# A change to a kernel

A Trainium2 kernel in raw Bass. Each change is traced through the code before it is run; then its result is given, and at the end why.

## The inputs

From the reference program:

~~~python
kernel_name = 'mk_seq_postln_d1_jaxref_r4_1a4246'
~~~

The reference program's inputs, by name, type and shape:

~~~text
L0_attn_hidden_states: float32 [16, 512, 256]
L0_attn_Wq: float32 [256, 256]
L0_attn_Wk: float32 [256, 256]
L0_attn_Wv: float32 [256, 256]
L0_attn_Wb: float32 [4, 256]
L0_attn_qconv_w: float32 [256, 4]
L0_attn_kconv_w: float32 [256, 4]
L0_attn_vconv_w: float32 [256, 4]
L0_attn_fir_short_w: float32 [4, 64, 3]
L0_attn_fir_long_w: float32 [4, 64, 63]
L0_attn_gate_w1: float32 [512, 288]
L0_attn_gate_b1: float32 [512]
L0_attn_gate_w2: float32 [16, 512]
L0_attn_log_temp: float32 [4]
L0_attn_base_bias: float32 [4, 4]
L0_attn_floor_raw: float32 [4, 4]
L0_attn_onorm_w: float32 [64]
L0_attn_Wo: float32 [256, 256]
L0_ffn_router_w: float32 [256, 8]
L0_ffn_router_b: float32 [8]
L0_ffn_we_gate: float32 [8, 256, 256]
L0_ffn_we_up: float32 [8, 256, 256]
L0_ffn_we_down: float32 [8, 256, 256]
~~~

## The kernel

This version passes the check below. Parts that the changes do not touch are left out, as marked.

~~~python
from contextlib import ExitStack
import concourse.bass as bass
from concourse import mybir
F32 = mybir.dt.float32
F32R = mybir.dt.float32r
BF16 = mybir.dt.bfloat16
U32 = mybir.dt.uint32
I32 = mybir.dt.int32
ALU = mybir.AluOpType
ACT = mybir.ActivationFunctionType
AX = mybir.AxisListType
P = 128
BATCH, SEQ, D = 16, 512, 256
HEADS, DH = 4, 64
TOKENS = BATCH * SEQ
TILES = TOKENS // P
TPB = SEQ // P
CH = D // P
PAIRS = BATCH // 2
PT = 2 * TPB
# ... lines 21 to 26 left out
def need(eng, sem, value):
    if isinstance(value, int) and value <= 0:
        return
    eng.wait_ge(sem, value)
def hold(eng, sem, value):
    need(eng, sem, value)
    if not isinstance(value, int):
        eng.nop(nofuse=True)
# ... lines 35 to 41 left out
def conv_and_fir(nc, t):
    G = BATCH * CH
    HALF = P // 2
    TB, RV, NF, XB, LAG = 8, 4, 3, 4, 4
# ... lines 46 to 53 left out
        def sem(name):
            sems.append(nc.alloc_semaphore(name="A_" + name))
            return sems[-1]
# ... lines 57 to 59 left out
        v_tok = sb("v_tok", [P, 2, TPB, D])
# ... lines 61 to 64 left out
        ident = sb("ident", [P, P])
# ... lines 66 to 69 left out
        place = [0]
# ... lines 71 to 171 left out
                def project(n):
                    s, m = n // CH, n % CH
                    pe.wait_ge(x_in[s % XB], 16 * (s // XB + 1))
                    need(pe, taps, 3 * (n - 1))
                    for c in range(CH):
                        mm = nc.tensor.matmul(ps_x[n % 2][:], wv[:, c, m * P:(m + 1) * P],
                                              x_t[:, s % XB, c, :], start=c == 0, stop=c == CH - 1)
                    mm.then_inc(projected, 1)
# ... lines 180 to 320 left out
NEXP, TOPK = 8, 2
CAP = TOKENS + P
GATE_HID = 512
STATS = 32
LANE = 32
PATHS = 4
HID_CH = GATE_HID // P
BLK = 32
NBLK = P // BLK
UNITS = PT * HEADS
ROW = D + 8
# ... lines 332 to 339 left out
def delta_and_gate(nc, t, keep):
    with ExitStack() as ctx:
# ... lines 342 to 345 left out
        def sem(name):
            return ctx.enter_context(nc.semaphore("B_" + name))
# ... lines 348 to 352 left out
        rw = sb("rw", [P, CH, LANE]); rb = sb("rb", [P, NEXP])
        bias16 = sb("bias16", [P, 16]); floor16 = sb("floor16", [P, 16]); itemp = sb("itemp", [P, HEADS])
        ident = sb("ident", [P, P]); upper = sb("upper", [P, P])
        before = sb("before", [P, P], BF16); ones = sb("ones", [P, P], BF16)
# ... lines 357 to 365 left out
        a_sb, at_t = area[:, 0], area[:, 1]
# ... lines 367 to 371 left out
        v_tok = sb("v_tok", [P, PT, D]); delta = sb("delta", [P, PT, D])
        xg = sb("xg", [P, CH, SEQ])
        sh = sb("sh", [P, 2, TPB, D]); lo = sb("lo", [P, 2, TPB, D]); x1, slot_u = keep["x1"], keep["slot_u"]
        hid = sb("hid", [P, HID_CH, SEQ])
        bnst = sb("bn", [P, PT, PATHS, HEADS, 6]); dm = sb("dm", [P, PT, STATS // 2]); gst = sb("gst", [P, PT, 3, STATS])
# ... lines 377 to 379 left out
        lbn = sb("lbn", [P, PT, 6]); mv = sb("mv", [P, PT, 2]); rstd = sb("rstd", [P, PT]); shift = sb("shift", [P, PT])
        rl = sb("rl", [P, PT, NEXP]); mx8 = sb("mx8", [P, PT, 8]); mi8 = sb("mi8", [P, PT, 8], U32)
        ef = sb("ef", [P, PT * TOPK]); oh = sb("oh", [P, PT * TOPK, NEXP])
        m_bf = sb("m_bf", [P, PT, NEXP], BF16); m_sum = sb("m_sum", [P, NEXP])
        tok2 = sb("tok2", [P, PT]); slot_f = sb("slot_f", [P, PT * TOPK])
        rk = sb("rk", [P, PT, NEXP])
# ... lines 386 to 392 left out
        B2, B3, B4, B5, SM, TR = (ps(n) for n in ("b2", "b3", "b4", "b5", "small", "turn"))
# ... lines 394 to 396 left out
        sl_in = [sem(f"short_long_in{i}") for i in range(2)]; x_in = [sem(f"x_in{i}") for i in range(2)]
        projected, tap3, taps, raw = sem("projected"), sem("tap3"), sem("taps"), sem("silu_done")
        squared, selected, norms_turned = sem("squared"), sem("selected"), sem("norms_turned")
        beta_mm, beta_th, beta_turned, beta_ok = sem("beta_mm"), sem("beta_th"), sem("beta_turned"), sem("beta_ok")
# ... lines 401 to 408 stand in the diff
        r_sx, r_s, r_o, r_out = sem("rec_sx"), sem("rec_s"), sem("rec_o"), sem("rec_out")
        st_dve, st_turned, st_kept = sem("stats_dve"), sem("stats_turned"), sem("stats_kept")
# ... lines 411 to 416 left out
        ln, ln_rt, x1_ok = sem("ln_dve"), sem("ln_rooted"), sem("x1_normed")
        x1_turned, x1_kept, rt_mm = sem("x1_turned"), sem("x1_kept"), sem("router_mm")
        rt, ranked, carried = sem("route_dve"), sem("ranked"), sem("carried")
        w1_high = sem("w1_high")
        rt_kept, rt_turned = sem("routes_kept"), sem("routes_turned")
# ... lines 422 to 425 left out
        SOLVE = 2 * (BLK - 2)
        LN, RT, ST = 8, 13, 10
        tails = (TR, B3)
        top2, m_acc = keep["top2"], keep["m_acc"]
        def hp(h):
            return slice((h % 2) * DH, (h % 2 + 1) * DH)
        with nc.Block() as block:
            @block.sync
            def _(sp):
# ... lines 435 to 474 left out
                def solve_dmas(p):
# ... lines 476 to 479 left out
                    hold(sp, a_out, 64 * (p + 1))
# ... lines 481 to 494 stand in the diff
                    for b in range(2):
                        sp.dma_start(tok("x1_d")[:, bass.ds(i * PT + b * TPB, TPB), :], x1[:, b, :, 0:D]).then_inc(x1_out, 16)
# ... lines 497 to 530 left out
            def _(pool):
# ... lines 532 to 549 left out
                for h, (op, base, mul) in enumerate(((ALU.is_gt, DH, -1), (ALU.is_ge, -DH, 1))):
                    for g in range(4):
                        one = headsel[:, g, 2 * g + h:2 * g + h + 1]
                        pool.affine_select(out=one, in_=one, compare_op=op, fill=0.0, base=base, pattern=[[0, 1]],
                                           channel_multiplier=mul).then_inc(pool_c, 1)
# ... lines 555 to 559 left out
                def mask_blocks(p):
                    pool.wait_ge(z_in, 64 * (p + 1))
                    pool.nop(nofuse=True)
                    pool.affine_select(out=z[:], in_=z[:], compare_op=ALU.is_gt, fill=0.0, base=0,
                                       pattern=[[1, BLK], [-1, BLK]], channel_multiplier=0).then_inc(masked, 1)
                    pool.wait_ge(masked, 2 * p + 1)
# ... lines 566 to 571 stand in the diff
                    v3 = lambda x: x.rearrange("p t (h d) -> p (t h) d", d=DH)
                    pool.wait_ge(sm_dve, 11 * (i + 1))
                    pool.wait_ge(st_dve, ST * (i + 1))
                    need(pool, mixp, 3 * half)
                    pool.tensor_tensor(v3(tmp[:]), v3(v_tok[:, b * TPB:(b + 1) * TPB]), p3(3), ALU.mult).then_inc(mixp, 1)
                    pool.tensor_tensor(v3(sh[:, b]), v3(sh[:, b]), p3(0), ALU.mult).then_inc(mixp, 1)
                    pool.wait_ge(mixp, 3 * half + 2)
                    pool.tensor_tensor(sh[:, b], sh[:, b], tmp[:], ALU.add).then_inc(mixp, 1)
                def scatter(i):
                    pool.wait_ge(rt, RT * (i + 1))
                    pool.nop(nofuse=True)
                    dispatch(pool, t, x1, slot_u, scattered)
                pool.memset(mt[:], 0.0).then_inc(pool_c, 1)
                pool.memset(xf[:], 0.0).then_inc(pool_c, 1)
# ... lines 586 to 597 stand in the diff
                with pool.Fori(1, PAIRS - 1) as i:
                    step(i, True, True)
                step(PAIRS - 1, True, False)
                pool.wait_ge(scattered, 16 * PT * TOPK * (PAIRS - 1))
            @block.tensor
            def _(pe):
                mm = nc.tensor.matmul
# ... lines 605 to 607 left out
                def project(p, g):
                    gg = g % 4
                    b, m = gg // CH, gg % CH
                    w = wk if g < 4 else wq
                    if g == 0:
                        pe.wait_ge(xa_in, 16 * (p + 1))
                    if g < 2:
                        need(pe, gelu_ok, 8 * (p - 1))
                    else:
                        pe.wait_ge(taps, 24 * p + 3 * (g - 1))
                    for c in range(CH):
                        i = mm(X[g % 2][:], w[:, c, m * P:(m + 1) * P], xa[:, c, b * SEQ:(b + 1) * SEQ],
                               start=c == 0, stop=c == CH - 1)
                    i.then_inc(projected, 1)
                def select(p, g):
                    pe.wait_ge(squared, 8 * p + g + 1)
                    for j in range(TPB):
                        i = mm(SM[j * LANE:(j + 1) * LANE, 0:P], headsel[:, g % 4, :], sq[:, g % 2, j * P:(j + 1) * P],
                               start=g % 4 == 0, stop=g % 4 == 3, skip_group_check=True)
# ... lines 627 to 634 stand in the diff
                                i = mm(SM[j * LANE:(j + 1) * LANE, (2 + b) * P:(3 + b) * P], wb[:, c, :],
                                       xa[:, c, b * SEQ + j * P:b * SEQ + (j + 1) * P], start=c == 0, stop=c == CH - 1,
                                       skip_group_check=True)
                    i.then_inc(beta_mm, 1)
                def turn_betas(p):
                    pe.wait_ge(beta_th, p + 1)
                    for b in range(2):
                        i = nc.tensor.transpose(SM[:, (2 + b) * P:(3 + b) * P], th[:, b * P:(b + 1) * P], ident[:])
                    i.then_inc(beta_turned, 1)
                def turn_k(p, j):
                    b, m = j // CH, j % CH
                    for q in range(TPB):
# ... lines 647 to 715 stand in the diff
                    pe.wait_ge(at_kept, 8 * (i + 1))
                    pe.nop(nofuse=True)
# ... lines 718 to 758 left out
                def recur(i, has_prev, has_next):
                    pe.wait_ge(s_zero, i + 1)
                    for s in range(TPB):
# ... lines 762 to 768 left out
                        if s:
                            pe.wait_ge(r_out, 4 * i + s)
                        for c in range(4):
                            b, m = c // 2, c % 2
                            tl = slice((b * TPB + s) * P, (b * TPB + s + 1) * P)
                            w = mm(B4[:, c * P:(c + 1) * P], q_t[:, m, tl], s_bd[:, c, :], start=c == 0, stop=False,
                                   skip_group_check=True)
# ... lines 776 to 781 stand in the diff
                            project_out(i - 1, 0)
                        if has_prev and s == 3:
                            turn_x1(i - 1, 0)
                        pe.wait_ge(r_r, 4 * i + s + 1)
                        for c in range(8):
                            b, h = c // 4, c % 4
                            w = mm(B2[:, c * DH:(c + 1) * DH], mt[:, (b * TPB + s) * HEADS + h, :], r_sb[:, b, h, :],
                                   start=True, stop=True)
# ... lines 790 to 795 stand in the diff
                                b, m = c // 2, c % 2
# ... lines 797 to 806 left out
                def gate(i, b, has_next):
# ... lines 808 to 827 left out
                    elif has_next:
                        pe.wait_ge(at_kept, 8 * (i + 2))
                    else:
                        pe.wait_ge(r_ub, 4 * (i + 1))
                    for c in range(HID_CH):
                        w = mm(B2[c * LANE:(c + 1) * LANE, :], w2[:, c, :], hid[:, c, :], start=True, stop=True)
                    w.then_inc(raw_mm, 1)
                def turn_logits(i, b, has_next):
                    half = 2 * i + b
                    if has_next and b == 0:
                        pe.wait_ge(rn_ok, 2 * (i + 2))
                    hold(pe, raw_kept, half + 1)
                    for j in range(TPB):
                        o = 128 + (b * TPB + j) * 16
                        w = mm(SM[:, o:o + 16], raw_logits[:, b, j * P:(j + 1) * P], sel[:], start=True, stop=True)
                    w.then_inc(logit_mm, 1)
# ... lines 844 to 864 left out
                def turn_x1(i, b):
                    pe.wait_ge(x1_ok, i + 1)
                    for m in range(CH):
                        if b:
                            pe.wait_ge(x1_kept, 4 * i + m + 1)
# ... lines 870 to 872 left out
                def router(i):
                    pe.wait_ge(x1_kept, 4 * (i + 1))
# ... lines 875 to 904 stand in the diff
                    recur(i, has_prev, has_next)
                    if has_next:
                        stage1b(i + 1, i - 1 if has_prev else None)
                    else:
                        router(i - 1)
                        turn_routes(i - 1)
                        rank(i - 1)
                    for b in range(2):
                        gate(i, b, has_next)
                    for b in range(2):
                        turn_logits(i, b, has_next)
                    if has_next:
                        merges(i + 1)
                    turn_mix(i)
                step(0, False, True)
# ... lines 920 to 922 left out
                end = PAIRS - 1
# ... lines 924 to 931 left out
            def _(act):
                A = nc.scalar.activation
# ... lines 934 to 940 left out
                def group_a(p, g):
                    gg = g % 4
                    act.wait_ge(projected, 8 * p + g + 1)
                    need(act, raw, 8 * p + g - 1)
                    need(act, squared, 8 * p + g - 1)
                    A(conv[:, g % 2], X[g % 2][:], ACT.Copy, scale=cw[:, g // 4, gg % CH, 3:4]).then_inc(tap3, 1)
# ... lines 947 to 960 left out
                def root_squares(p, kq):
                    act.wait_ge(selected, 8 * p + 4 * kq + 4)
                    if kq:
                        act.wait_ge(norms_turned, 2 * p + 1)
                    else:
                        need(act, norms_turned, 2 * p)
                    A(nr[:], SM[:, 0:P], ACT.Sqrt, bias=eps6[:, 0:1]).then_inc(rooted, 1)
                def keep_routes(i):
# ... lines 969 to 996 stand in the diff
                    cp = lambda out, in_: A(out, in_, ACT.Copy).then_inc(m_act, 1)
# ... lines 998 to 1017 left out
                def recur(i, has_prev, has_next):
# ... lines 1019 to 1031 stand in the diff
                        if has_prev and s == 3:
                            keep_x1(i - 1, 1)
# ... lines 1034 to 1080 left out
                def keep_x1(i, b):
                    act.wait_ge(wo_mm, 4 * (i + 1))
                    for m in range(CH):
                        act.wait_ge(x1_turned, 4 * i + 2 * b + m + 1)
# ... lines 1085 to 1092 stand in the diff
                def step(i, has_prev, has_next):
                    recur(i, has_prev, has_next)
# ... lines 1095 to 1111 left out
            def _(dve):
# ... lines 1113 to 1133 left out
                def taps_of(p, g):
                    gg = g % 4
                    dve.wait_ge(tap3, 8 * p + g + 1)
                    for k in range(1, TAPS):
                        need(dve, taps, 24 * p + 3 * g + k - 1)
                        V.scalar_tensor_tensor(conv[:, g % 2, k:], X[g % 2][:, :SEQ - k],
                                               cw[:, g // 4, gg % CH, 3 - k:4 - k], conv[:, g % 2, k:],
                                               ALU.mult, ALU.add).then_inc(taps, 1)
# ... lines 1142 to 1148 stand in the diff
                    dve.wait_ge(k_turned, 4 * p + j + 1)
                    rk_ = rn[:, 0].rearrange("p (t h) -> p t h", h=HEADS)[:, b * TPB:(b + 1) * TPB, 2 * m:2 * m + 2]
                    V.tensor_tensor(
# ... lines 1152 to 1183 stand in the diff
                        ts = slice(2 * jj, 2 * jj + 2)
                        dve.wait_ge(a_mm, 8 * p + n_ + 1)
                        if n_ == 0:
                            need(dve, m_pe, 14 * p)
                        V.tensor_tensor(a_sb[:, ts, par::2, :],
# ... lines 1189 to 1205 stand in the diff
                        need(dve, solve, k)
                        V.tensor_tensor(zt[:, 0:left, 0:j], z[:, j + 1:, j:j + 1].to_broadcast([P, left, j]),
                                        z[:, j:j + 1, 0:j].to_broadcast([P, left, j]), ALU.mult).then_inc(solve, 1)
                        dve.wait_ge(solve, k + 1)
                        V.tensor_tensor(z[:, j + 1:, 0:j], z[:, j + 1:, 0:j], zt[:, 0:left, 0:j], ALU.add).then_inc(solve, 1)
                        k += 2
                    dve.wait_ge(solve, SOLVE * (p + 1))
                    V.tensor_copy(zt[:], z[:].rearrange("p i k -> p k i")).then_inc(zt_ok, 1)
                def merge(i, k):
# ... lines 1215 to 1233 left out
                    else:
# ... lines 1235 to 1247 stand in the diff
                    bb = beta[:].rearrange("p (b t) h -> p b t h", t=TPB)
# ... lines 1249 to 1251 left out
                    dve.wait_ge(rn_ok, 2 * (i + 1))
                    for s in range(TPB):
                        dve.wait_ge(r_p, 4 * i + s + 1)
                        V.tensor_tensor(r_sb[:].rearrange("p b h d -> p b (h d)"), vv[:, :, s, :],
                                        B2[:].rearrange("p (b c) -> p b c", b=2), ALU.subtract).then_inc(r_r1, 1)
                        dve.wait_ge(r_r1, 4 * i + s + 1)
                        V.tensor_tensor(r_sb[:], r_sb[:], bb[:, :, s, :].unsqueeze(3).to_broadcast([P, 2, HEADS, DH]),
# ... lines 1259 to 1274 stand in the diff
                            for q in range(2):
                                hs = slice(q * DH, (q + 1) * DH)
# ... lines 1277 to 1293 stand in the diff
                    c = ST * i
                    dve.wait_ge(st_dve, c + 1)
                    need(dve, st_turned, 2 * i)
                    V.tensor_tensor(g[:, :, :, 0], f[:, :, :, 1], f[:, :, :, 4], ALU.add).then_inc(st_dve, 1)
                    V.tensor_tensor(dm[:], f[:, :, :, 1], f[:, :, :, 4], ALU.subtract).then_inc(st_dve, 1)
# ... lines 1299 to 1386 left out
                def add_out(i, b):
                    dve.wait_ge(x_in[b], 16 * (i + 1))
                    for j in range(2):
# ... lines 1390 to 1404 stand in the diff
                    dve.wait_ge(ln, LN * i + 7)
                    V.scalar_tensor_tensor(shift[:], mv[:, :, 0], -1.0, rstd[:], ALU.mult, ALU.mult).then_inc(ln, 1)
                def choose(i):
# ... lines 1408 to 1414 stand in the diff
                    for j in range(PT):
                        w = V.max(mx8[:, j], rl[:, j])
                    w.then_inc(rt, 1)
# ... lines 1418 to 1437 left out
                def place(i):
# ... lines 1439 to 1445 stand in the diff
                    dve.wait_ge(rt, c + 9)
                    V.tensor_reduce(slot_f[:], oh[:], AX.X, ALU.add).then_inc(rt, 1)
                    dve.wait_ge(rt, c + 10)
                    dve.nop(nofuse=True)
                    V.tensor_copy(slot_u[:], slot_f[:]).then_inc(rt, 1)
# ... lines 1451 to 1459 left out
                def step(i, has_prev, has_next):
# ... lines 1461 to 1473 stand in the diff
                    step(i, True, True)
                step(PAIRS - 1, True, False)
# ... lines 1476 to 1482 stand in the diff
EXTRA = NEXP
# ... lines 1484 to 1492 left out
        def sem(name):
            return ctx.enter_context(nc.semaphore("C_" + name))
# ... lines 1495 to 1503 left out
        ident = sb("ident", [P, P]); ones = sb("ones", [P, P], BF16); zero = sb("zero", [P, NEXP + EXTRA, ROW]); inowhere = sb("inowhere", [P, NEXP + EXTRA], I32)
# ... lines 1505 to 1520 left out
        lbn = sb("lbn", [P, 2, G4, 6]); mv = sb("mv", [P, 2, G4, 2]); rstd = sb("rstd", [P, 2, G4]); shift = sb("shift", [P, 2, G4])
# ... lines 1522 to 1531 left out
        a_turned, a_kept, y_mm, y_kept = (sem(n) for n in ("a_turned", "a_kept", "y_mm", "y_kept"))
# ... lines 1533 to 1602 left out
                def scatter(j, u, q):
                    hold(pool, dest_ok, j + 1)
                    hold(pool, y_kept, j + 1)
                    pool.indirect_dma_start(t["y_d"][:, :], bass.IndirectOffsetOnAxis(ap=dest[:, q:q + 1], axis=0),
                                            yb[:, u], None).then_inc(y_out[u], 16)
# ... lines 1608 to 1814 left out
                def place(j, q):
                    u = q % 2
                    dve.wait_ge(x_in[q], 4 * (j - q) + 16)
                    if not isinstance(j, int) or j > 3:
                        dve.wait_ge(y_out[u], 8 * (j - u) - 16)
                    V.scalar_tensor_tensor(dest[:, q:q + 1], xb[:, q, SECOND:SECOND + 1], ex[:, bass.ds(j, 1)],
                                           xb[:, q, TOK2:TOK2 + 1], ALU.is_equal, ALU.add).then_inc(dest_ok, 1)
# ... lines 1822 to 1898 left out
            "x1": sb("x1", [P, 2, TPB, ROW]), "slot_u": sb("slot_u", [P, PT * TOPK], U32),
# ... lines 1900 to 1938 left out
~~~

## The check

Each version is built for the chip and then run in the instruction-level simulator with its race detector on. The run must end, and the outputs must be finite and agree with the reference within bounds. A version can fail by a data race, a semaphore race, a deadlock, NaN or inf, wrong values, a read of memory that it has not written, or a refusal by the build. The simulator fills memory that was never written with NaN and refuses most reads of bytes that still belong to an earlier tile.

## Change 1, to the kernel above

~~~diff
--- before.py
+++ after.py
@@ -401,8 +401,9 @@
         rooted, rn_ok = sem("norm_rooted"), sem("norm_ok")
         k_turned, k_kept, k_back, kt_kept = sem("k_turned"), sem("k_kept"), sem("k_back"), sem("kt_kept")
         a_mm, a_kept, at_mm, at_kept = sem("a_mm"), sem("a_kept"), sem("at_mm"), sem("at_kept")
+        at_masked = sem("at_masked")
         a_out, z_in, masked, solve, zt_ok = sem("a_out"), sem("z_in"), sem("z_masked"), sem("solve"), sem("zt_ok")
-        x_out, x_back = sem("x_out"), sem("x_back")
+        x_out, xt_out, x_back = sem("x_out"), sem("xt_out"), sem("x_back")
         m_pe, m_dve, m_act = sem("merge_pe"), sem("merge_dve"), sem("merge_act")
         s_zero, r_p, r_q, r_r1, r_r, r_u, r_ub = (sem(n) for n in (
             "s_zero", "rec_p", "rec_q", "rec_r1", "rec_r", "rec_u", "rec_ub"))
@@ -481,14 +482,18 @@
                     for k in range(NBLK):
                         sp.dma_start(z[k * BLK:(k + 1) * BLK], t["scr_a"][k].rearrange("i u k -> u i k")).then_inc(z_in, 16)
                 def solved_dmas(p):
+                    hold(sp, solve, SOLVE * (p + 1))
+                    sp.dma_start(t["scr_x"][:], z[:]).then_inc(x_out, 16)
                     hold(sp, zt_ok, p + 1)
-                    sp.dma_start(t["scr_x"][:], z[:]).then_inc(x_out, 16)
-                    sp.dma_start(t["scr_xt"][:], zt[:]).then_inc(x_out, 16)
-                    hold(sp, x_out, 32 * (p + 1))
+                    sp.dma_start(t["scr_xt"][:], zt[:]).then_inc(xt_out, 16)
+                    hold(sp, x_out, 16 * (p + 1))
                     for k in range(NBLK):
                         s = slice(k * BLK, (k + 1) * BLK)
                         c = (k % 2) * BLK
                         sp.dma_start(xf[s, :, c:c + BLK], t["scr_x"][s].rearrange("u i k -> i u k")).then_inc(x_back, 16)
+                    hold(sp, xt_out, 16 * (p + 1))
+                    for k in range(NBLK):
+                        s = slice(k * BLK, (k + 1) * BLK)
                         sp.dma_start(mt[s, :, s], t["scr_xt"][s].rearrange("u k i -> k u i")).then_inc(x_back, 16)
                 def store_x1(i):
                     hold(sp, x1_ok, i + 1)
@@ -566,6 +571,12 @@
                     pool.nop(nofuse=True)
                     pool.affine_select(out=z[:], in_=z[:], compare_op=ALU.not_equal, fill=1.0, base=0,
                                        pattern=[[1, BLK], [-1, BLK]], channel_multiplier=0).then_inc(masked, 1)
+                def mask_at(p):
+                    pool.wait_ge(at_kept, 8 * (p + 1))
+                    pool.nop(nofuse=True)
+                    flat = at_t.rearrange("p t h s -> p (t h) s")
+                    pool.affine_select(out=flat, in_=flat, compare_op=ALU.is_ge, fill=0.0, base=0,
+                                       pattern=[[0, UNITS], [1, P]], channel_multiplier=-1).then_inc(at_masked, 1)
                 def mix_pool(i, b):
                     half = 2 * i + b
                     p3 = lambda k: lg[:, 16 * b:16 * b + 16, k:k + 1].to_broadcast([P, 16, DH])
@@ -586,12 +597,14 @@
                 zero_state(0)
                 pool.wait_ge(pool_c, POOL_C + 2)
                 mask_blocks(0)
+                mask_at(0)
                 def step(i, has_prev, has_next):
-                    if has_prev:
-                        scatter(i - 1)
                     if has_next:
                         zero_state(i + 1)
                         mask_blocks(i + 1)
+                        mask_at(i + 1)
+                    if has_prev:
+                        scatter(i - 1)
                     for b in range(2):
                         mix_pool(i, b)
                 step(0, False, True)
@@ -627,8 +640,9 @@
                     i.then_inc(selected, 1)
                 def turn_norms(p, kq):
                     hold(pe, rooted, 2 * p + kq + 1)
-                    nc.tensor.transpose(SM[:, 2 * P:3 * P], nr[:], ident[:]).then_inc(norms_turned, 1)
+                    nc.tensor.transpose(SM[:, P:2 * P], nr[:], ident[:]).then_inc(norms_turned, 1)
                 def betas(p):
+                    need(pe, beta_ok, 2 * p)
                     for b in range(2):
                         for c in range(CH):
                             for j in range(TPB):
@@ -647,69 +661,67 @@
                         s = slice((b * TPB + q) * P, (b * TPB + q + 1) * P)
                         i = nc.tensor.transpose((TR, B2)[j % 2][:, q * P:(q + 1) * P], kraw[:, m, s], ident[:])
                     i.then_inc(k_turned, 1)
+                quad = (B2, B3, B4, B5)
+                def a_products(p, jj):
+                    for c in range(4):
+                        s = slice((2 * jj + c // 2) * P, (2 * jj + c // 2 + 1) * P)
+                        for par in range(2):
+                            kk = k_t[hp(par), c % 2, s]
+                            i = mm(quad[2 * (jj % 2) + par][:, c * P:(c + 1) * P], kk, kk, start=True, stop=True)
+                            if c == 3:
+                                i.then_inc(a_mm, 1)
+                def at_products(p, jj):
+                    for c in range(4):
+                        s = slice((2 * jj + c // 2) * P, (2 * jj + c // 2 + 1) * P)
+                        for par in range(2):
+                            i = mm(quad[2 * (jj % 2) + par][:, c * P:(c + 1) * P], k_t[hp(par), c % 2, s],
+                                   q_t[hp(par), c % 2, s], start=True, stop=True)
+                            if c == 3:
+                                i.then_inc(at_mm, 1)
                 def stage1b(p, last=None):
                     select(p, 3)
+                    if last is not None:
+                        pe.wait_ge(x1_kept, 4 * (last + 1))
                     turn_k(p, 0)
                     turn_k(p, 1)
                     turn_norms(p, 0)
-                    project(p, 4)
-                    pe.wait_ge(rn_ok, 2 * p + 1)
-                    betas(p)
-                    if last is not None:
-                        router(last)
                     project(p, 5)
-                    turn_betas(p)
                     for j in (2, 3):
                         pe.wait_ge(k_kept, 4 * p + j - 1)
                         turn_k(p, j)
-                    if last is not None:
-                        turn_routes(last)
-                        rank(last)
                     for j in range(4):
                         b, m = j // CH, j % CH
                         pe.wait_ge(k_kept, 4 * p + j + 1)
-                        if j == 1 and last is not None:
-                            pe.wait_ge(rt, RT * last + 8)
                         if j >= 2:
                             pe.wait_ge(kt_kept, 4 * p + j - 1)
                         for q in range(TPB):
-                            i = nc.tensor.transpose((B5, B3)[j % 2][:, q * P:(q + 1) * P],
+                            i = nc.tensor.transpose((B5, B4)[j % 2][:, q * P:(q + 1) * P],
                                                     k_tok[:, b * TPB + q, m * P:(m + 1) * P], ident[:])
                         i.then_inc(k_back, 1)
-                    pe.wait_ge(beta_ok, 2 * p + 2)
+                    pe.wait_ge(kt_kept, 4 * (p + 1))
+                    for jj in range(2):
+                        a_products(p, jj)
+                    if last is not None:
+                        router(last)
+                    project(p, 6)
+                    for jj in range(2, 4):
+                        pe.wait_ge(a_kept, 8 * p + 2 * (jj - 1))
+                        a_products(p, jj)
                     select(p, 4)
-                    project(p, 6)
-                    select(p, 5)
                     project(p, 7)
-                    quad = (B2, B3, B4, B5)
-                    pe.wait_ge(kt_kept, 4 * (p + 1))
-                    for jj in range(PT // 2):
-                        if jj == 1:
-                            need(pe, r_out, 4 * p)
-                        if jj >= 2:
-                            pe.wait_ge(a_kept, 8 * p + 2 * (jj - 1))
-                        for c in range(4):
-                            s = slice((2 * jj + c // 2) * P, (2 * jj + c // 2 + 1) * P)
-                            for par in range(2):
-                                kk = k_t[hp(par), c % 2, s]
-                                i = mm(quad[2 * (jj % 2) + par][:, c * P:(c + 1) * P], kk, kk, start=True, stop=True)
-                                if c == 3:
-                                    i.then_inc(a_mm, 1)
-                    select(p, 6)
-                    select(p, 7)
-                    for jj in range(PT // 2):
+                    if last is not None:
+                        turn_routes(last)
+                    for g in range(5, 8):
+                        select(p, g)
+                    for jj in range(4):
                         if jj < 2:
                             pe.wait_ge(a_kept, 8 * p + 6 + 2 * jj)
                         else:
                             pe.wait_ge(at_kept, 8 * p + 2 * (jj - 1))
-                        for c in range(4):
-                            s = slice((2 * jj + c // 2) * P, (2 * jj + c // 2 + 1) * P)
-                            for par in range(2):
-                                i = mm(quad[2 * (jj % 2) + par][:, c * P:(c + 1) * P], k_t[hp(par), c % 2, s],
-                                       q_t[hp(par), c % 2, s], start=True, stop=True)
-                                if c == 3:
-                                    i.then_inc(at_mm, 1)
+                        at_products(p, jj)
                     turn_norms(p, 1)
+                    if last is not None:
+                        rank(last)
                 def merges(i):
                     pe.wait_ge(x_back, 128 * (i + 1))
                     pe.wait_ge(a_kept, 8 * (i + 1))
@@ -776,6 +788,10 @@
                         w.then_inc(r_q, 1)
                         if has_next:
                             project(i + 1, s)
+                            if s == 0:
+                                betas(i + 1)
+                            if s == 1:
+                                turn_betas(i + 1)
                             if s:
                                 select(i + 1, s - 1)
                         if has_prev and s == 0:
@@ -790,6 +806,10 @@
                         w.then_inc(r_u, 1)
                         if has_prev and s == 3:
                             turn_x1(i - 1, 1)
+                        if has_next and s == 3:
+                            project(i + 1, 4)
+                        if s == 0:
+                            pe.wait_ge(at_masked, i + 1)
                         pe.wait_ge(r_ub, 4 * i + s + 1)
                         if s < TPB - 1:
                             for c in range(4):
@@ -875,30 +895,35 @@
                     for b in range(2):
                         for m in range(CH):
                             for j in range(TPB):
-                                w = mm(B3[j * LANE:(j + 1) * LANE, b * P:(b + 1) * P], rw[:, m, :],
+                                w = mm(TR[j * LANE:(j + 1) * LANE, b * P:(b + 1) * P], rw[:, m, :],
                                        o_t[:, b, m, j * P:(j + 1) * P], start=m == 0, stop=m == 1, skip_group_check=True)
                     w.then_inc(rt_mm, 1)
                 def turn_routes(i):
                     pe.wait_ge(rt_kept, i + 1)
                     for b in range(2):
-                        w = nc.tensor.transpose(B3[:, (2 + b) * P:(3 + b) * P], route[:, b * P:(b + 1) * P], ident[:])
+                        w = nc.tensor.transpose(TR[:, (2 + b) * P:(3 + b) * P], route[:, b * P:(b + 1) * P], ident[:])
                     w.then_inc(rt_turned, 1)
                 def rank(i):
                     pe.wait_ge(rt, RT * i + 7)
-                    at, end = 0, PT * NEXP
-                    mm(B3[:, at:end], before[:], m_bf[:].rearrange("p t e -> p (t e)"), start=True, stop=False,
+                    at, end = 2 * P, 2 * P + PT * NEXP
+                    mm(SM[:, at:end], before[:], m_bf[:].rearrange("p t e -> p (t e)"), start=True, stop=False,
                        skip_group_check=True)
                     for j in range(PT - 1):
-                        mm(B3[:, at + NEXP * (j + 1):end].rearrange("p (t e) -> p t e", e=NEXP), ones[:],
+                        mm(SM[:, at + NEXP * (j + 1):end].rearrange("p (t e) -> p t e", e=NEXP), ones[:],
                            m_bf[:, j:j + 1, :].to_broadcast([P, PT - 1 - j, NEXP]), start=False, stop=False,
                            skip_group_check=True)
-                    mm(B3[:, at:end].rearrange("p (t e) -> p t e", e=NEXP), ones[:],
+                    mm(SM[:, at:end].rearrange("p (t e) -> p t e", e=NEXP), ones[:],
                        m_acc[:].unsqueeze(1).to_broadcast([P, PT, NEXP]), start=False, stop=True,
                        skip_group_check=True).then_inc(ranked, 1)
                 for g in range(4):
                     project(0, g)
+                    if g == 0:
+                        betas(0)
+                    if g == 1:
+                        turn_betas(0)
                     if g:
                         select(0, g - 1)
+                project(0, 4)
                 stage1b(0)
                 merges(0)
                 def step(i, has_prev, has_next):
@@ -969,28 +994,34 @@
                     act.wait_ge(rt_mm, i + 1)
                     act.wait_ge(beta_turned, min(i + 3, PAIRS) if isinstance(i, int) else i + 3)
                     need(act, rt_turned, i)
-                    A(route[:], B3[:, 0:2 * P], ACT.Copy).then_inc(rt_kept, 1)
-                def stage1b(p, last=None):
-                    group_b(p, 3)
-                    root_squares(p, 0)
-                    group_a(p, 4)
+                    A(route[:], TR[:, 0:2 * P], ACT.Copy).then_inc(rt_kept, 1)
+                def tanh(p):
                     act.wait_ge(beta_mm, p + 1)
                     need(act, beta_turned, p)
                     need(act, rt_turned, p - 2)
                     A(th[:], SM[:, 2 * P:4 * P], ACT.Tanh, scale=0.5).then_inc(beta_th, 1)
+                def stage1b(p, last=None):
+                    root_squares(p, 0)
+                    group_a(p, 4)
                     group_a(p, 5)
+                    for j in range(4):
+                        act.wait_ge(k_back, 4 * p + j + 1)
+                        A(k_t[:, j % CH, (j // CH) * SEQ:(j // CH + 1) * SEQ], (B5, B4)[j % 2][:], ACT.Copy).then_inc(kt_kept, 1)
+                    group_b(p, 4)
                     if last is not None:
                         keep_routes(last)
-                    group_b(p, 4)
+                    group_a(p, 6)
                     group_b(p, 5)
-                    for j in range(4):
-                        act.wait_ge(k_back, 4 * p + j + 1)
-                        A(k_t[:, j % CH, (j // CH) * SEQ:(j // CH + 1) * SEQ], (B5, B3)[j % 2][:], ACT.Copy).then_inc(kt_kept, 1)
-                    group_a(p, 6)
                     group_a(p, 7)
                     group_b(p, 6)
                     group_b(p, 7)
                     root_squares(p, 1)
+                    for n_ in range(PT):
+                        jj, par = n_ // 2, n_ % 2
+                        act.wait_ge(at_mm, 8 * p + n_ + 1)
+                        A(at_t[:, 2 * jj:2 * jj + 2, par::2, :],
+                          (B2, B3, B4, B5)[n_ % 4][:].rearrange("p (t m s) -> p t m s", t=2, m=2),
+                          ACT.Copy).then_inc(at_kept, 1)
                 def merge(i, k):
                     c = lambda x: x.rearrange("p (u k) -> p u k", k=BLK)
                     c2 = lambda x: x.rearrange("p (u k) -> p u k", k=2 * BLK)
@@ -1019,13 +1050,15 @@
                     for s in range(TPB):
                         if has_next:
                             group_a(i + 1, s)
+                        if has_next and s == 0:
+                            tanh(i + 1)
                         if has_prev and s == 2:
                             root_norm(i - 1)
                         if has_prev and s == 3:
                             keep_x1(i - 1, 0)
                         act.wait_ge(r_u, 4 * i + s + 1)
                         A(u_sb[:].rearrange("p b h d -> p (b h d)"), B2[:], ACT.Copy).then_inc(r_ub, 1)
-                        if has_next and s < 3:
+                        if has_next:
                             group_b(i + 1, s)
                         if has_prev and s == 2:
                             apply_norm(i - 1)
@@ -1085,8 +1118,9 @@
                         A(o_t[:, b, m, :], tails[m][:], ACT.Copy).then_inc(x1_kept, 1)
                 for g in range(4):
                     group_a(0, g)
-                    if g < 3:
-                        group_b(0, g)
+                    if g == 0:
+                        tanh(0)
+                    group_b(0, g)
                 stage1b(0)
                 for k in range(5):
                     merge(0, k)
@@ -1142,7 +1176,7 @@
                 def norm(p, kq):
                     dve.wait_ge(norms_turned, 2 * p + kq + 1)
                     V.reciprocal(rn[:, kq].rearrange("p (b t h) -> p t b h", b=2, h=HEADS),
-                                 SM[:, 2 * P:3 * P].rearrange("p (t r) -> p t r", r=LANE)[:, :, 0:8].rearrange(
+                                 SM[:, P:2 * P].rearrange("p (t r) -> p t r", r=LANE)[:, :, 0:8].rearrange(
                                      "p t (b h) -> p t b h", h=HEADS)).then_inc(rn_ok, 1)
                 def keep_k(p, j):
                     b, m = j // CH, j % CH
@@ -1152,32 +1186,19 @@
                         k_tok[:, b * TPB:(b + 1) * TPB, m * P:(m + 1) * P].rearrange("p t (h d) -> p t h d", d=DH),
                         (TR, B2)[j % 2][:].rearrange("p (t h d) -> p t h d", h=2, d=DH),
                         rk_.unsqueeze(3).to_broadcast([P, TPB, 2, DH]), ALU.mult).then_inc(k_kept, 1)
-                def last_stats(i):
-                    dve.wait_ge(r_out, 4 * (i + 1))
-                    for part in range(3):
-                        w = bn(i, TPB - 1, part)
-                    w.then_inc(st_dve, 1)
                 def stage1b(p, last=None, first=False):
                     norm(p, 0)
                     dve.wait_ge(rn_ok, 2 * p + 1)
                     keep_k(p, 0)
                     keep_k(p, 1)
-                    taps_of(p, 4)
                     dve.wait_ge(beta_turned, p + 1)
                     tanh = SM[:, 2 * P:4 * P].rearrange("p (t r) -> p t r", r=LANE)[:, :, 0:HEADS]
                     V.tensor_scalar(beta[:], tanh, 0.5, 0.5, ALU.mult, ALU.add).then_inc(beta_ok, 1)
                     V.tensor_scalar(nbeta[:], tanh, -0.5, -0.5, ALU.mult, ALU.add).then_inc(beta_ok, 1)
-                    if last is not None:
-                        choose(last)
-                    taps_of(p, 5)
                     keep_k(p, 2)
                     keep_k(p, 3)
-                    if last is not None:
-                        place(last)
-                    if not first:
-                        last_stats(p - 1)
-                    taps_of(p, 6)
-                    taps_of(p, 7)
+                    taps_of(p, 4)
+                    taps_of(p, 5)
                     dve.wait_ge(beta_ok, 2 * (p + 1))
                     for n_ in range(PT):
                         jj, par = n_ // 2, n_ % 2
@@ -1189,17 +1210,19 @@
                                         (B2, B3, B4, B5)[n_ % 4][:].rearrange("p (t m s) -> p t m s", t=2, m=2),
                                         nbeta[:, ts, par::2].unsqueeze(3).to_broadcast([P, 2, 2, P]),
                                         ALU.mult).then_inc(a_kept, 1)
-                    for n_ in range(PT):
-                        jj, par = n_ // 2, n_ % 2
-                        dve.wait_ge(at_mm, 8 * p + n_ + 1)
-                        V.tensor_tensor(at_t[:, 2 * jj:2 * jj + 2, par::2, :],
-                                        (B2, B3, B4, B5)[n_ % 4][:].rearrange("p (t m s) -> p t m s", t=2, m=2),
-                                        upper[:].unsqueeze(1).unsqueeze(1).to_broadcast([P, 2, 2, P]),
-                                        ALU.mult).then_inc(at_kept, 1)
+                    taps_of(p, 6)
+                    taps_of(p, 7)
+                    if last is not None:
+                        choose(last)
+                    if not first:
+                        stats(p - 1)
                     norm(p, 1)
+                    if last is not None:
+                        place(last)
                 def solver(p):
                     dve.wait_ge(masked, 2 * (p + 1))
-                    need(dve, x_out, 32 * p)
+                    need(dve, x_out, 16 * p)
+                    need(dve, xt_out, 16 * p)
                     k = SOLVE * p
                     for j in range(1, BLK - 1):
                         left = BLK - 1 - j
@@ -1235,13 +1258,12 @@
                         cp(mt[0:64, 0:8, 64:128], c2(B4[0:64, :]))
                         dve.wait_ge(m_pe, 14 * i + 13)
                         cp(mt[0:64, 16:24, 64:128], c2(B2[0:64, :]))
-                def bn(i, s, part):
+                def bn(s, k):
                     for b in range(2):
                         n_ = b * TPB + s
-                        srcs = (sh[:, b, s], lo[:, b, s], v_tok[:, n_], delta[:, n_])
-                        for k in ((0,), (1,), (3, 2))[part]:
-                            for h in range(HEADS):
-                                w = V.bn_stats(bnst[:, n_, (0, 1, 3, 2)[k], h, :], srcs[k][:, h * DH:(h + 1) * DH])
+                        src = (sh[:, b, s], lo[:, b, s], v_tok[:, n_], delta[:, n_])[k]
+                        for h in range(HEADS):
+                            w = V.bn_stats(bnst[:, n_, (0, 1, 3, 2)[k], h, :], src[:, h * DH:(h + 1) * DH])
                     return w
                 def recur(i, has_prev, has_next):
                     vv = v_tok[:].rearrange("p (b t) c -> p b t c", t=TPB)
@@ -1259,16 +1281,28 @@
                                         ALU.mult).then_inc(r_r, 1)
                         if has_next:
                             taps_of(i + 1, s)
-                        if has_prev and s < 2:
-                            add_out(i - 1, s)
-                        if has_prev and s == 2:
-                            scale_norm(i - 1)
-                        if s:
-                            if s == 1:
-                                for b in range(2):
-                                    dve.wait_ge(sl_in[b], 16 * (1 + 2 * HEADS) * (i + 1))
-                            dve.wait_ge(r_out, 4 * i + s)
-                            bn(i, s - 1, 0)
+                        if s == 0:
+                            if has_prev:
+                                add_out(i - 1, 0)
+                                row_stats(i - 1, 0)
+                            for q in range(TPB):
+                                bn(q, 2)
+                        if s == 1 and has_prev:
+                            add_out(i - 1, 1)
+                            row_stats(i - 1, 1)
+                        if s == 2:
+                            if has_prev:
+                                scale_norm(i - 1)
+                            bn(0, 1)
+                            dve.wait_ge(r_out, 4 * i + 2)
+                            bn(1, 3)
+                        if s == 3:
+                            bn(1, 1)
+                            dve.wait_ge(r_out, 4 * i + 3)
+                            bn(2, 3)
+                            for q in (2, 3):
+                                bn(q, 0)
+                                bn(q, 1)
                         if s < TPB - 1:
                             dve.wait_ge(r_sx, 3 * i + s + 1)
                             dve.wait_ge(r_q, 4 * i + s + 1)
@@ -1277,17 +1311,21 @@
                                 V.tensor_tensor(s_bd[hs, :, hs], s_bd[hs, :, hs],
                                                 B5[hs, :].rearrange("p (c d) -> p c d", d=P)[:, :, hs],
                                                 ALU.add).then_inc(r_s, 1)
-                        if s:
-                            bn(i, s - 1, 1)
+                        if s == 1:
+                            for b in range(2):
+                                dve.wait_ge(sl_in[b], 16 * (1 + 2 * HEADS) * (i + 1))
+                            bn(0, 0)
+                        if s == 2:
+                            bn(1, 0)
                         dve.wait_ge(r_o, 4 * i + s + 1)
                         V.tensor_tensor(dl[:, :, s, :].rearrange("p b (h d) -> p b h d", d=DH),
                                         B4[:].rearrange("p (b h d) -> p b h d", h=HEADS, d=DH),
                                         qn[:, :, s, :].unsqueeze(3).to_broadcast([P, 2, HEADS, DH]),
                                         ALU.mult).then_inc(r_out, 1)
-                        if has_prev and s == 1:
-                            norm_stats(i - 1)
-                        if s:
-                            bn(i, s - 1, 2)
+                        if s == 0 or s == 3:
+                            dve.wait_ge(r_out, 4 * i + s + 1)
+                            w = bn(s, 3)
+                    w.then_inc(st_dve, 1)
                 def stats(i):
                     f = bnst[:].rearrange("p t k h s -> p t (k h) s")
                     g = gst[:, :, 1].rearrange("p t (a s) -> p t a s", s=2)
@@ -1390,15 +1428,16 @@
                         dve.wait_ge(wo_mm, 4 * i + 2 * b + j + 1)
                         V.tensor_tensor(x1[:, b, 2 * j:2 * j + 2, 0:D], x1[:, b, 2 * j:2 * j + 2, 0:D],
                                         tails[j][:].rearrange("p (t c) -> p t c", c=D), ALU.add).then_inc(ln, 1)
-                def norm_stats(i):
-                    dve.wait_ge(ln, LN * i + 4)
-                    for n_ in range(PT):
-                        w = V.bn_stats(lbn[:, n_], x1[:, n_ // TPB, n_ % TPB, 0:D])
-                    w.then_inc(ln, 1)
-                    hold(dve, ln, LN * i + 5)
-                    for n_ in range(PT):
-                        w = V.bn_aggr(mv[:, n_], lbn[:, n_])
-                    w.then_inc(ln, 1)
+                def row_stats(i, b):
+                    dve.wait_ge(ln, LN * i + 2 * b + 2)
+                    for j in range(TPB):
+                        w = V.bn_stats(lbn[:, b * TPB + j], x1[:, b, j, 0:D])
+                    if b:
+                        w.then_inc(ln, 1)
+                        hold(dve, ln, LN * i + 5)
+                        for n_ in range(PT):
+                            w = V.bn_aggr(mv[:, n_], lbn[:, n_])
+                        w.then_inc(ln, 1)
                 def scale_norm(i):
                     dve.wait_ge(ln_rt, i + 1)
                     V.reciprocal(rstd[:], rstd[:]).then_inc(ln, 1)
@@ -1408,7 +1447,7 @@
                     c = RT * i
                     at = bass.ds(i * (PT * TOPK), PT * TOPK)
                     dve.wait_ge(rt_turned, i + 1)
-                    V.tensor_tensor(rl[:], B3[:, 2 * P:4 * P].rearrange("p (t r) -> p t r", r=LANE)[:, :, 0:NEXP],
+                    V.tensor_tensor(rl[:], TR[:, 2 * P:4 * P].rearrange("p (t r) -> p t r", r=LANE)[:, :, 0:NEXP],
                                     rb[:].unsqueeze(1).to_broadcast([P, PT, NEXP]), ALU.add).then_inc(rt, 1)
                     hold(dve, rt, c + 1)
                     dve.nop(nofuse=True)
@@ -1439,7 +1478,7 @@
                     c = RT * i
                     o4 = oh[:].rearrange("p (t k) e -> p t k e", k=TOPK)
                     dve.wait_ge(ranked, i + 1)
-                    V.tensor_tensor(rk[:], B3[:, 0:PT * NEXP].rearrange("p (t e) -> p t e", e=NEXP),
+                    V.tensor_tensor(rk[:], SM[:, 2 * P:2 * P + PT * NEXP].rearrange("p (t e) -> p t e", e=NEXP),
                                     base8[:].unsqueeze(1).to_broadcast([P, PT, NEXP]), ALU.add).then_inc(rt, 1)
                     dve.wait_ge(rt, c + 8)
                     V.tensor_tensor(o4, o4, rk[:].unsqueeze(2).to_broadcast([P, PT, TOPK, NEXP]), ALU.mult).then_inc(rt, 1)
@@ -1461,13 +1500,11 @@
                     recur(i, has_prev, has_next)
                     if has_next:
                         stage1b(i + 1, i - 1 if has_prev else None)
+                        solver(i + 1)
                     else:
                         choose(i - 1)
+                        stats(i)
                         place(i - 1)
-                        last_stats(i)
-                    stats(i)
-                    if has_next:
-                        solver(i + 1)
                     merge_and_mix(i, has_next)
                 step(0, False, True)
                 with dve.Fori(1, PAIRS - 1) as i:
@@ -1476,7 +1513,7 @@
                 end = PAIRS - 1
                 for b in range(2):
                     add_out(end, b)
-                norm_stats(end)
+                    row_stats(end, b)
                 scale_norm(end)
                 choose(end)
                 place(end)
~~~

### Trace

1. The diff, hunk by hunk.
- 401: new semaphores `at_masked`, `xt_out`.
- 481: `solved_dmas` splits the `x_out` count of 32 into `x_out` and `xt_out`, 16 each.
- 566, 586: Pool `mask_at` masks `at_t` in place; `scatter` moves behind it.
- 627: `turn_norms` writes `SM[:, P:2P]`; `betas` waits on `beta_ok`.
- 647: PE `stage1b` reordered; `k_back` goes to (B5, B4); the waits on `rn_ok`, `beta_ok`, `rt`, `r_out` go; a wait on `x1_kept` comes.
- 776, 790: `betas`, `turn_betas`, `project(i+1,4)` and a wait on `at_masked` enter PE `recur`.
- 875: router and routes move B3 to TR; `rank` moves B3 to `SM[:, 256:320]`.
- 969 to 1085: ACT `tanh` moves to `recur`; ACT now copies `at_t`; `group_b(·,3)` moves.
- 1142 to 1189: DVE `norm` reads `SM[:, P:2P]`; `stage1b` reordered; `stats` moves in.
- 1235 to 1277: `bn` redistributed; 1390: `row_stats`.
- 1408, 1439: `choose` reads TR, `place` reads SM; 1461: step order; 1476: `row_stats` in the tail.

2. DMA counts. Per pair: one store on `x_out`, one on `xt_out`, eight loads on `x_back`, so 128 per pair, matching `pe.wait_ge(x_back, 128 * (i + 1))`. Can `z` leave too early? `hold(sp, solve, SOLVE*(p+1))` is 60 at p=0, the last DVE write of `z`. The following `tensor_copy` only reads `z`. `solver(p)` waits for both counts at 16p before rewriting `z` and `zt`. `x_out` and `xt_out` each have one DMA in flight, and PE waits for the total of `x_back`, which closes it.

3. `mask_at`. Pool on SBUF is legal. It waits `at_kept >= 8(p+1)`, now raised by ACT alone. The predicate s − partition >= 0 keeps an upper triangle; the construction of `upper` is left out. PE waits `at_masked >= i+1` at s=0 before the lines after `r_ub`. ACT's rewrite of `at_t` for pair p+1 waits `at_mm`, raised by PE matmuls issued after `recur(p)`, which follow that wait. Ordered.

4. SM is one `ps` tensor, written up to column 512, so one 2 KiB bank. The Trainium skill, page "PSUM — Partial Sum Buffer", states that two engines on one bank × quadrant collide even on disjoint columns, and that a `first_mm` matmul clears the written-bits of the whole bank on its quadrants. Users now, in the printed lines: `select` (0:128, PE), `root_squares` (ACT read), `turn_norms`/`norm` (128:256), `betas`/`tanh`/`turn_betas`/`beta` (256:512), `rank`/`place` (256:320), `turn_logits` (128:256).

5. Written-bits of the `select` groups. In the prologue: `betas(0)` at g=0, then `turn_betas(0)` at g=1, then `select(0,0)` with `start=True`. In `recur` the same: s=0 `betas`, s=1 `turn_betas` then `select(i+1,0)`. Both precede the group's start. `select(p,4..7)` has `project`, `turn_routes` between, none on SM. `rank` follows `turn_norms(p,1)`, after the group's end. No group is cut.

6. Does PE write SM while DVE reads the betas? DVE `stage1b(0)`: `norm(0,0)`, wait `rn_ok >= 1`, `keep_k(0,0)`, `keep_k(0,1)`, two reads of `SM[:, 256:512]`, `keep_k(0,2)`, `keep_k(0,3)`. PE's next SM write after `turn_norms(p,0)` is `select(p,4)`. It follows waits on `k_kept >= 4p+4` and `a_kept >= 8p+4`; the `a_kept` writes follow `dve.wait_ge(beta_ok, 2(p+1))`. The removed `beta_ok` wait is thereby replaced. `betas(p+1)` has `need(pe, beta_ok, 2p+2)`.

7. `turn_betas` against `tanh`: it waits `beta_th`. `select(p,0)` comes behind it in PE order. `tanh(p)` waits `beta_mm`. `root_squares(p,0)` waits `selected >= 8p+4`, after `turn_betas`. `turn_norms` waits `rooted`. Closed.

8. `rank(last)` against `norm(p,1)`, step i=1, p=2, last=0. PE: `turn_norms(2,1)` raises `norms_turned` to 6, then `rank(0)` waits `rt >= 7`. DVE: `choose(0)`, `stats(1)`, `norm(2,1)` waiting `norms_turned >= 6`, then `place(0)`. The count 7 comes from `choose(0)`, since `place` raises the eighth increment only after `ranked`. So `choose(0)` lies before `norm(2,1)` in DVE order, and `rt >= 7` says nothing about `norm`. Once `norms_turned` is 6, PE issues nine matmuls into `SM[:, 256:320]` on all 128 partitions, while DVE is released by that same increment to read `SM[:, 128:256]`. `rank` holds no wait on `rn_ok`. Before the change `rank` wrote B3 and this pair did not exist. Same bank, same quadrants, two engines, no ordering: a bank conflict. It first arises at i=1 and repeats up to i=6. At step 7 `has_next` is false and `norm` is not called.

9. Other neighbours of `rank`. ACT's `root_squares(p,1)` precedes `turn_norms(p,1)` through `rooted`. `place(last)` reads `SM[:, 256:320]` after `ranked`; the next PE write to SM is `turn_logits`, which waits `rn_ok >= 2(i+2)`, raised by `norm(p,1)`, which lies before `place`. It also holds on `raw_kept`, whose producer is left out; undecided.

10. `betas(i+1)` at s=0 of `recur` against earlier SM readers: it follows `r_out`-free lines at s=0, and the readers of the logits and `turn_mix` are left out.

11. TR. `turn_k(p,0)` overwrites TR after `x1_kept >= 4(last+1)`, ACT's last tail read. `router` follows `kt_kept >= 4(p+1)`, behind `k_back` and `k_kept >= 4p+4`, so DVE has finished reading TR. `turn_routes` waits `rt_kept`; `choose` waits `rt_turned`. Sound.

12. B4. `k_back` j=1 writes B4 after `k_kept >= 4p+2`. DVE's last B4 read in `recur` (s=3, `r_out`) precedes `norm(p,0)`, and `keep_k` follows `dve.wait_ge(rn_ok, ...)` and, now, a wait on `r_out >= 4i+4`. `a_products(p,1)` writes B4 after `kt_kept`. `a_products(p,0)` writes B3 behind the `x1_kept` wait.

13. Cycles? PE `project(p,5)` waits `taps >= 24p+12`, that is `taps_of(p,3)` in `recur`. `project(p,6)` needs `taps_of(p,4)`, before the `a_kept` loop. `project(p,7)` needs `taps_of(p,5)`. DVE's n_=4 waits `a_mm >= 8p+5`, which needs `project(p,6)` and `a_kept >= 8p+2`, both reachable. `keep_routes(last)` waits `beta_turned >= last+3 = p+1`, raised in `recur`. ACT `group_a(p,7)` needs `project(p,7)`, behind `select(p,4)`, fed by `group_b(p,4)` earlier. No cycle in the printed lines.

14. `bn`. `bn(0,1)` at s=2 reads `lo` after the `sl_in` waits at s=1; `bn(s,3)` follows `r_out` waits for s=0,1,2,3. All sixteen (s,k) pairs are covered: k=2 four times, k=3 four, k=0 at 0,1,2,3, k=1 at 0,1,2,3. `st_dve` rises once. `row_stats` waits `ln >= 8i+2` and `8i+4`; totals remain 8.

15. Weighing. DMA counts, masks, TR, B4 and the waits close. The pair of step 8 is unordered on every schedule from step i=1: PE's `rank` writes the SM bank while DVE's `norm(p,1)` reads it. The columns are disjoint, so it is a bank conflict and not an overlap of bytes. The item of step 9 is only possible and comes later. The forecast is a data race on the SM bank.

Verdict before the run: it fails with a data race (chance of passing: 38 in 100).

### Result

The version failed with a data race.

~~~text
PsumBankConflict: PSUM bank conflict (core 0): DVE READ(B_ps_small) and the earlier PE WRITE(B_ps_small) both use PSUM bank 6, partitions 0-31, and nothing orders them: the earlier instruction is PE instruction #1983 and engine DVE is only synchronized with PE instructions through #1974.
Prior Instruction I-4771 :  PE Matmult out=[dt.float32@B_ps_small_set+256:[[512, 128], [1, 64]]] in=[dt.bfloat16@m_acc_set:[[8, 128], [0, 8], [1, 8]], dt.bfloat16@B_ones_set:[[128, 128], [1, 128]]] start_tensor_calc=False stop_tensor_calc=True tile_size=(128, 128) tile_position=(0, 0)  update:S[B_ranked]++1
Current Instruction I-7497 : DVE Reciprocal wait:S[B_norms_turned]>=R[DVE_tmp_7494] out=[dt.float32@B_rn_set+32:[[64, 128], [4, 4], [16, 2], [1, 4]]] in=[dt.float32@B_ps_small_set+128:[[512, 128], [32, 4], [1, 8]]]  update:S[B_norm_ok]++1
~~~

## Trying a fix

Step 8 found it: PE #1983, `rank`'s last matmul into `SM[:, 256:320]`, meets DVE's `norm(p, 1)` reciprocal, synchronized only through #1974, the `norms_turned` transpose. `rank` needs that `rn_ok` count. Step 9's `place` read of SM lacks a printed wait too.

~~~diff
--- before.py
+++ after.py
@@ -722,4 +722,5 @@
                     turn_norms(p, 1)
                     if last is not None:
+                        pe.wait_ge(rn_ok, 2 * (p + 1))
                         rank(last)
                 def merges(i):
@@ -916,4 +917,5 @@
                        m_acc[:].unsqueeze(1).to_broadcast([P, PT, NEXP]), start=False, stop=True,
                        skip_group_check=True).then_inc(ranked, 1)
+                    pe.wait_ge(rt, RT * i + 8)
                 for g in range(4):
                     project(0, g)
~~~

`norm(p, 1)` raises `rn_ok` to 2p+2 before DVE reaches `place`, so the first wait orders the pair without a cycle. The first operation of `place` raises `rt` to 13i+8 and needs only `ranked`, already raised, so the second wait is reachable. What remains is a hidden conflict with SM, B3 or B4 in left-out lines, likely around the gate or `turn_mix`; the counts themselves look safe. Chance of passing: 72 in 100.

The patched version passed the check.

The run confirms that the patched version passes the simulator's check; it was not run on a chip. The `rn_ok` wait cures the reported pair and gives up the overlap of `rank(last)` with `norm(p, 1)`. The wait at the end of `rank` holds PE's later work until `place` has read SM; no run tested it alone, so its need is not proven. That #1974 is the `norms_turned` transpose is likely, as nine matmuls fit the gap; the message does not name it.

## Why change 1 failed

The rule is in the Trainium skill, page "PSUM — Partial Sum Buffer": two engines may not use one bank × quadrant unordered, even on disjoint columns. In the kernel before the change `rank` wrote B3, another bank than the one `norm` reads.

On a chip, by that page, an overlap in time raises `PSUM_COLLISION` and can give the reader wrong data.

The trace in hindsight. Step 8 decided it, and its counts hold on recount: `norms_turned` 6 at p=2, `rt >= 7` from `choose(0)`, nine matmuls, steps i=1 to 6.

Step 9 left `place` against `turn_logits` undecided on left-out lines. The patched version ends `rank` with a wait on `rt`, so it does not carry that pair unordered; whether the wait is needed was not run. Step 10 rested on left-out lines too. The pass shows only that the simulator found no conflict there in the patched version. Step 3 rested on the unprinted construction of `upper`; the finite, matching outputs of the patched version support the mask in the simulator.

To carry over. When a matmul output is moved into a PSUM bank that another engine uses, list every read and write of that bank by another engine near the new write, in the quadrants that it touches and whatever the columns. Each must be ordered before or after the new write. Where the other access comes first, at least one wait ahead of the write must need that access's own completion or something ordered after it; a count raised by an instruction earlier in that engine's queue does not do. Where it comes later, it must wait for the write.
